# A change to a kernel

A Trainium2 kernel in raw Bass. Each change is traced through the code before it is run; then its result is given, and at the end why.

## The inputs

The reference program's inputs, by name, type and shape:

~~~text
L0_attn_x: float32 [4, 2048, 256]
L0_attn_rkv_w: float32 [1536, 256]
L0_attn_out_w: float32 [256, 512]
L0_attn_time_decay: float32 [256]
L0_attn_time_first: float32 [256]
L0_attn_time_decay_rev: float32 [256]
L0_attn_time_first_rev: float32 [256]
L0_ffn_gate_w: float32 [32, 256]
L0_ffn_gate_b: float32 [32]
L0_ffn_w1: float32 [32, 257, 1024]
L0_ffn_w2: float32 [32, 1025, 256]
L1_attn_wq: float32 [256, 256]
L1_attn_wk: float32 [256, 256]
L1_attn_wv: float32 [256, 256]
L1_ffn_router_prob: float32 [4, 512, 4]
L1_ffn_norm_w: float32 [256]
L1_ffn_norm_b: float32 [256]
L1_ffn_q_w: float32 [256, 256]
L1_ffn_q_b: float32 [256]
L1_ffn_k_w: float32 [256, 256]
L1_ffn_k_b: float32 [256]
L1_ffn_v_w: float32 [256, 256]
L1_ffn_v_b: float32 [256]
L1_ffn_o_w: float32 [256, 256]
L1_ffn_o_b: float32 [256]
~~~

## The kernel

This version passes the check below. Parts that the changes do not touch are left out, as marked.

~~~python
from contextlib import ExitStack
import concourse.bass as bass
from concourse import mybir
F32 = mybir.dt.float32
F32R = mybir.dt.float32r
ALU = mybir.AluOpType
ACT = mybir.ActivationFunctionType
AX_X = mybir.AxisListType.X
P = 128
B, T, D = 4, 2048, 256
TOK = B * T
GT = 512
J = GT // P
NG = TOK // GT
CC = D // P
EPS = 1e-5
def wait(eng, sem, value, step=None):
    if isinstance(value, int):
        if value > 0:
            eng.wait_ge(sem, value)
        return
    eng.wait_ge(sem, value)
    if step is not None:
        eng.sem_inc(step, 1)
def peeled(eng, n, body, last=False):
    body(0)
    end = n - 1 if last else n
    if end > 1:
        with eng.Fori(1, end) as i:
            body(i)
    if last:
        body(n - 1)
# ... lines 33 to 37 left out
    def __init__(self, eng, sem, per_round, step=None):
        self.eng, self.sem, self.per, self.step = eng, sem, per_round, step
# ... lines 40 to 48 left out
    def link(self, ins, apart=False):
# ... lines 50 to 53 left out
class Mem:
# ... lines 55 to 60 left out
    def sb(self, name, shape, dt=F32):
        return self.ctx.enter_context(self.nc.sbuf_tensor(f"{self.tag}_{name}", shape, dt))
    def ps(self, name, shape, dt=F32):
        return self.ctx.enter_context(self.nc.psum_tensor(f"{self.tag}_{name}", shape, dt))
    def sem(self, name):
        self.sems.append(self.nc.alloc_semaphore(name=f"{self.tag}_{name}"))
        return self.sems[-1]
def group(v, g):
    if isinstance(g, int):
        return v[g]
    n = len(v.shape)
    axes = " ".join("abcdef"[:n - 1])
    return v[bass.ds(g, 1)].rearrange(f"o {axes} -> (o a) {' '.join('abcdef'[1:n - 1])}")
# ... lines 74 to 78 left out
        ins = nc.vector.bn_stats(stats[:, j, :], src[:, j, :])
    ch.link(ins, apart=True)
    for j in range(J):
        ins = nc.vector.bn_aggr(mv[:, j, :], stats[:, j, :])
# ... lines 83 to 88 left out
        ins = nc.vector.tensor_scalar(dst[:, j, :], src[:, j, :], mv[:, j, 0:1], rstd[:, j:j + 1],
                                      ALU.subtract, ALU.mult)
    return ins
def phase_norm_x(nc, x_v, ident_d, xnT_d):
    with ExitStack() as ctx:
# ... lines 94 to 96 left out
        XT = [m.sb(f"XT{u}", [P, CC, GT]) for u in range(2)]
# ... lines 98 to 102 left out
        ident = m.sb("ident", [P, P])
        PT = [m.ps(f"PT{u}", [P, CC, GT]) for u in range(2)]
        loaded = [m.sem(f"loaded{u}") for u in range(2)]
        stored = [m.sem(f"stored{u}") for u in range(2)]
        const_ld, half_set, var_ready, rstd_ready, xn_ready = (m.sem(n) for n in (
            "const_ld", "half_set", "var_ready", "rstd_ready", "xn_ready"))
        turned, evac, dve_chain, pool_chain, dve_step, pool_step = (m.sem(n) for n in (
# ... lines 110 to 112 left out
        R = NG // 2
# ... lines 114 to 116 left out
            def body(i):
                for u in range(2):
                    wait(sp, xn_ready, 2 * i + u - 1)
                    sp.dma_start(X[u][:, :, :], group(x_v, 2 * i + u)).then_inc(loaded[u], 16)
# ... lines 121 to 124 left out
            def body(i):
                ch.start(i)
                for u in range(2):
                    g = 2 * i + u
                    wait(dve, loaded[u], 16 * i + 16)
                    ln_stats(nc, ch, X[u], stats, mv, var_ready)
                    wait(dve, rstd_ready, g + 1)
                    wait(dve, turned, g - 1)
                    ln_apply(nc, X[u], mv, rstd, XN[u]).then_inc(xn_ready, 1)
# ... lines 134 to 139 left out
            def body(i):
                ch.start(i)
                for u in range(2):
                    g = 2 * i + u
                    wait(pool, xn_ready, g)
                    wait(pool, var_ready, g + 1, pool_step)
                    ln_rstd(nc, ch, mv, veps, rstd, nhalf, rstd_ready)
# ... lines 147 to 150 left out
            def body(i):
                for u in range(2):
                    g = 2 * i + u
                    wait(pe, xn_ready, g + 1)
                    wait(pe, evac, g - 1)
                    for c in range(CC):
                        for j in range(J):
                            ins = nc.tensor.transpose(PT[u][:, c, j * P:(j + 1) * P],
                                                      XN[u][:, j, c * P:(c + 1) * P], ident[:, :])
                    ins.then_inc(turned, 1)
# ... lines 161 to 163 left out
            def body(i):
                for u in range(2):
                    g = 2 * i + u
                    wait(act, turned, g + 1)
                    wait(act, stored[u], 16 * i)
                    nc.scalar.activation(XT[u][:, :, :], PT[u][:, :, :], ACT.Copy).then_inc(evac, 1)
                    wait(act, evac, g + 1)
                    act.dma_start(group(out_v, g), XT[u][:, :, :]).then_inc(stored[u], 16)
# ... lines 172 to 174 left out
def phase_attention(nc, tag, H, DH, scale, qk_d, v_d, out_d, ident_d):
    N = B * H
    NBLK = T // P
    W = 512
    NCH = T // W
    NQ = 3 * DH
# ... lines 181 to 239 left out
    with ExitStack() as ctx:
# ... lines 241 to 250 left out
        ident = m.sb("ident", [P, P])
# ... lines 252 to 265 left out
        const_ld, preset, ring_put, ring_got, nm_ready, nmr_split, nmr_ready, mrow = (m.sem(n) for n in (
# ... lines 267 to 289 left out
        def _(sp):
            sp.dma_start(ident[:, :], ident_d).then_inc(const_ld, 16)
            sp.wait_ge(preset, NBUF)
            def load(it, s):
# ... lines 294 to 304 left out
            def m_row(it, s):
                wait(sp, nmr_ready, it + 1, sp_step)
                for h in HALVES:
                    for a in range(2):
                        row = h + NQ + a
                        sp.dma_start(QT[s % NBUF][row:row + 1, :].bitcast(F32),
                                     NMR[:, a, :].bitcast(F32)).then_inc(mrow, 16)
            def store(it, s, seq):
                if TWO:
                    wait(sp, ring_got, seq + 1, sp_step)
                    sp.dma_start(group(out_d, it), O[s % 2][:, :, :]).then_inc(ostored[s % 2], 16)
                    return
                wait(sp, norm_done, it + 1, sp_step)
                for c in range(NCH):
                    sp.dma_start(group(out_d, it)[:, c * W:(c + 1) * W],
                                 O[s % 2][c * DH:(c + 1) * DH, :]).then_inc(ostored[s % 2], 16)
# ... lines 321 to 335 left out
        def _(pool):
# ... lines 337 to 344 left out
            def m_parts(it, seq):
# ... lines 346 to 349 left out
                nc.gpsimd.tensor_tensor(NMR[:, 1, :], NMF[:, :], NMR[:, 0, :].bitcast(F32),
                                        ALU.subtract).then_inc(nmr_ready, 1)
            def add(it, s, i):
# ... lines 353 to 355 left out
                nc.gpsimd.tensor_tensor(SUM[i % 2][:, :, :], PB[:, a:a + NCH, :],
                                        PB[:, b:b + NCH, :], ALU.add).then_inc(sum_done, 1)
# ... lines 358 to 372 left out
        def _(pe):
            pe.wait_ge(const_ld, 16)
# ... lines 375 to 386 left out
            def max_turn(it, seq, r):
                wait(pe, nm_ready, it + 1)
                wait(pe, ring_got, seq - RING + 1, pe_step)
                nc.tensor.transpose(MX[r][0:NBLK, 0, 0:P], NM[:, :], ident[:, :]).then_inc(ring_put, 1)
# ... lines 391 to 407 left out
            def sums(it, s, i):
                if i == 0:
                    wait(pe, ls_ready, it)
                wait(pe, sum_done, PAIRS * it + i + 1)
                for c in range(NCH):
                    ins = nc.tensor.matmul(L[c * VW:(c + 1) * VW, :], ONES[:, :], SUM[i % 2][:, c, :],
                                           start=(i == 0), stop=(i == PAIRS - 1))
                ins.then_inc(l_done, 1)
# ... lines 416 to 427 left out
            def outputs(n, s, t):
                for kb in range(NBLK):
                    if value_step(kb) == t:
                        values(n, s, kb)
                for i in range(0 if TWO else PAIRS):
                    if sum_step(i) == t:
                        sums(n, s, i)
# ... lines 435 to 452 left out
        def _(act):
            def exps(it, s, t):
# ... lines 455 to 459 left out
                nc.scalar.activation(PB[:, t % NPB, :], SP_[(NSB * s + t) % NSR][:, :],
                                     ACT.Exp, scale=scale).then_inc(exp_done, 1)
            def put_values(it, s):
# ... lines 463 to 465 left out
                nc.scalar.activation(AVS[s % 2][:, :], AV[:, :], ACT.Copy).then_inc(avs_ready, 1)
            def put_sums(it):
                wait(act, rec_done, NCH * it)
                wait(act, l_done, PAIRS * (it + 1))
                nc.scalar.activation(LS[:, :], L[:, :], ACT.Copy).then_inc(ls_ready, 1)
# ... lines 471 to 483 left out
        def _(dve):
# ... lines 485 to 498 left out
            def normalise_turned(it, s, seq, r):
# ... lines 500 to 502 left out
                nc.vector.reciprocal(REC[s % 2][:, :, :], FO[:, :, :, DH]).then_inc(rec_done, 1)
                wait(dve, rec_done, it + 1)
                wait(dve, ostored[s % 2], 8 * NSTORE * it - 8 * NSTORE * (s % 2))
                nc.vector.tensor_tensor(out, FO[:, :, :, 0:DH],
                                        REC[s % 2][:, :, :].to_broadcast([P, W // P, NCH, DH]),
                                        ALU.mult).then_inc(ring_got, 1)
            def invert(it, s, q):
# ... lines 510 to 512 left out
                part = slice(q * W // NCH, (q + 1) * W // NCH)
                nc.vector.reciprocal(REC[s % 2][:, part], LS[:, part]).then_inc(rec_done, 1)
            def normalise(it, s):
# ... lines 516 to 518 left out
                nc.vector.tensor_tensor(O[s % 2][:, :], AVS[s % 2][:, :], REC[s % 2][:, :],
                                        ALU.mult).then_inc(norm_done, 1)
# ... lines 521 to 525 left out
            def outputs(n, s, t):
                for q in range(NCH):
                    if sum_step(PAIRS - 1) + 3 + 2 * q == t:
                        invert(n, s, q)
                if sum_step(PAIRS - 1) + 3 + 2 * NCH == t:
                    normalise(n, s)
            def window(n, s):
                for t in range(NSB):
                    tile = tile_at(t)
                    if tile and later(n, tile[0]):
                        maxima(n + tile[0], tile[1], *place(n, s, "max", tile))
                    if not TWO:
                        for unit in running(n, s, t):
                            outputs(*unit)
                    if TWO and t == OUT_STEP and (not isinstance(n, int) or n > 0):
                        normalise_turned(n - 1, s + NBUF - 1, *place(n, s, "out"))
                    if t == TURN_AT and later(n, 1):
                        take_turned(n + 1, *place(n, s, "turn"))
            rounds(dve, window)
            if TWO:
                normalise_turned(N - 1, N - 1, TAIL, TAIL % RING)
# ... lines 547 to 576 stand in the diff
        ROW = {0: 1, 1: 2, 2: 0}
        def span(dr, c):
# ... lines 579 to 733 stand in the diff
def phase_rows(nc, tag, src_kind, src, x_d, xnew_d, ident_d, post_kind, post, xn_d=None):
    E4 = T // GT
    NL = 3 if post_kind == "sliced" else 2
    H, DH = (HEADS1, DH1) if post_kind == "rope" else (HEADS2, DH2)
    with ExitStack() as ctx:
        m = Mem(nc, ctx, tag)
        X = [m.sb(f"X{u}", [P, J, D]) for u in range(2)]
        XN = [m.sb(f"XN{u}", [P, J, D]) for u in range(2)]
        TMP = m.sb("TMP", [P, J, D])
        XT = [m.sb(f"XT{u}", [P, CC, GT]) for u in range(2)]
        stats, mv, veps, rstd = ([m.sb(f"{q}{k}", [P, J] + e) for k in range(NL)]
                                 for q, e in (("stats", [6]), ("mv", [2]), ("veps", []), ("rstd", [])))
        nhalf = m.sb("nhalf", [P, J])
        ident = m.sb("ident", [P, P])
        PT = m.ps("PT", [P, CC, GT])
        if src_kind != "heads":
            PA = m.ps("PA", [P, J, D])
# ... lines 751 to 753 left out
        elif src_kind == "experts":
# ... lines 755 to 758 left out
        if post_kind == "gate":
# ... lines 760 to 762 left out
            PG = m.ps("PG", [EXPERTS, GT])
# ... lines 764 to 769 left out
        if post_kind == "rope":
# ... lines 771 to 776 left out
            PQ = m.ps("PQ", [P, GT])
        if post_kind == "sliced":
            XI = [m.sb(f"XI{u}", [P, J, D]) for u in range(2)]
            NW = m.sb("NW", [P, 2, D])
            BC = m.sb("BC", [P, 2, CC])
# ... lines 782 to 787 left out
        (const_ld, half_set, vb_set, a_done, var, rs, xnew, xn_ready, xi_ready, turned, xt,
         proj, vproj, post_done, v_done, chain, pool_chain, ro, qk_put, qk_got, hi_done,
         split_done, step, pstep, sstep, pe_step) = (m.sem(n) for n in names)
        a_ld, x_ld, x_st, n_st, l_st = ([m.sem(f"{n}{u}") for u in range(2)]
# ... lines 792 to 800 left out
        def before(b, e, k=1):
# ... lines 802 to 807 left out
        def _(sp):
            def const(dst, ap):
                sp.dma_start(dst, ap).then_inc(const_ld, 16)
# ... lines 811 to 826 left out
            def load(b, e):
# ... lines 828 to 833 left out
                elif src_kind == "experts":
                    wb = group(src[0], b)
                    sp.dma_start(A[u][:, :], wb[:, e * GT:(e + 1) * GT]).then_inc(a_ld[u], 16)
                    sp.dma_start(A2[u][:, :], group(src[1], b)).then_inc(a_ld[u], 16)
# ... lines 838 to 842 left out
                sp.dma_start(X[u][:, :, :], group(tokens(x_d), g)).then_inc(x_ld[u], 16)
            def store(b, e):
                g, u = E4 * b + e, e % 2
                wait(sp, xnew, g + 1, sstep)
                sp.dma_start(group(tokens(xnew_d), g), X[u][:, :, :]).then_inc(x_st[u], 16)
                if xn_d is not None:
                    wait(sp, xn_ready, g + 1, sstep)
                    sp.dma_start(group(tokens(xn_d), g), XN[u][:, :, :]).then_inc(n_st[u], 16)
# ... lines 851 to 867 left out
            def body(b):
                for e in range(E4):
                    load(b, e)
                    if before(b, e):
                        store(*before(b, e))
                        if before(b, e, LAG):
                            store_post(*before(b, e, LAG))
# ... lines 875 to 884 left out
        def _(pool):
# ... lines 886 to 895 left out
            def ln_scale(b, e, k):
                r = NL * (E4 * b + e) + k
                wait(pool, var, r + 1, pstep)
                nc.gpsimd.tensor_scalar(veps[k][:, :], mv[k][:, :, 1], EPS, None,
                                        ALU.add).then_inc(pool_chain, 1)
# ... lines 901 to 903 left out
            def split(b, e, ks):
                g, u = E4 * b + e, e % 2
                for k in ks:
# ... lines 907 to 911 left out
                    nc.gpsimd.tensor_tensor(LO[u][:, k, :], QF[k % 2][:, :], HI[u][:, k, :].bitcast(F32),
                                            ALU.subtract).then_inc(split_done, 1)
            def body(b):
                for e in range(E4):
                    turned_qk = before(b, e, 2) if post_kind == "rope" else None
                    ln_scale(b, e, 0)
                    if turned_qk:
                        split(*turned_qk, range(0, 2))
                    for k in range(1, NL):
                        ln_scale(b, e, k)
                    if turned_qk:
                        split(*turned_qk, range(2, 4))
# ... lines 924 to 928 left out
        def _(pe):
            pe.wait_ge(const_ld, 16 * NCONST)
# ... lines 931 to 955 left out
            def project(b, e):
                g, u = E4 * b + e, e % 2
                wait(pe, xt, g + 1)
                if post_kind == "gate":
# ... lines 960 to 963 left out
                    ins.then_inc(proj, 1)
                    return
                if post_kind == "rope":
                    for j in range(J):
# ... lines 968 to 972 left out
                        ins.then_inc(proj, 1)
# ... lines 974 to 1010 left out
            def body(b):
                for e in range(E4):
                    if e == 0 and isinstance(b, int) and b == 0:
                        source(b, e)
                    if before(b, e):
                        project(*before(b, e))
                    if following(b, e, E4):
                        source(*following(b, e, E4))
                    turn(b, e)
# ... lines 1020 to 1025 left out
        def _(act):
# ... lines 1027 to 1035 left out
            def post_act(b, e):
# ... lines 1037 to 1043 left out
                if post_kind == "sliced":
                    wait(act, l_st[u], stored_by(b, e))
                    for a in range(2):
                        wait(act, proj, 2 * g + a + 1)
                        for c in range(CC):
                            nc.scalar.activation(HI[u][:, 2 * a + c, :], PO[a][:, c, :], ACT.Identity,
                                                 bias=BC[:, a, c:c + 1]).then_inc(hi_done, 1)
# ... lines 1051 to 1065 left out
            def body(b):
                for e in range(E4):
                    if before(b, e):
                        post_act(*before(b, e))
                    copy_turned(b, e)
# ... lines 1071 to 1178 left out
def phase_experts(nc, lg_d, xn_d, w1_d, w2_d, pick_d, ident_d, w_d, o_d):
# ... lines 1180 to 1184 left out
    with ExitStack() as ctx:
# ... lines 1186 to 1202 left out
        OS = m.sb("OS", [P, EG, D])
        ident = m.sb("ident", [P, P])
# ... lines 1205 to 1214 left out
        w1_ld, w2_ld, x_ld = ([m.sem(f"{n}{u}") for u in range(2)] for n in ("w1_ld", "w2_ld", "x_ld"))
# ... lines 1216 to 1219 left out
        def part(v, eg, k):
# ... lines 1221 to 1224 left out
        def _(sp):
# ... lines 1226 to 1231 left out
            def load(eg, u):
                wait(sp, h_put, eg - 1, sp_step)
                for k in range(4):
                    sp.dma_start(W1[u][:, k, :, :], part(w1_v, eg, k)).then_inc(w1_ld[u], 16)
                wait(sp, o_put, eg - 1, sp_step)
                for k in range(4):
                    sp.dma_start(W2[u][:, k, :, :], part(w2_v, eg, k)).then_inc(w2_ld[u], 16)
            for eg in range(2):
                load(eg, eg)
            for b in range(2, B):
                sp.wait_ge(xb_used, b - 1)
                sp.dma_start(XB[b % 2][:, :, :], xb_v[b]).then_inc(x_ld[b % 2], 16)
# ... lines 1244 to 1255 left out
        def _(dve):
# ... lines 1257 to 1260 left out
            nc.vector.reciprocal(rtotal[:, :], total[:, :]).then_inc(soft, 1)
            dve.wait_ge(soft, 1)
            nc.vector.tensor_scalar(LG[:, :], LG[:, :], rtotal[:, 0:1], None, ALU.mult).then_inc(soft, 1)
# ... lines 1264 to 1268 left out
            nc.vector.tensor_tensor(LG[:, :], LG[:, :], RP[:, :], ALU.subtract).then_inc(w_done, 1)
# ... lines 1270 to 1277 left out
            dve.wait_ge(const_ld, 64)
            def round_(eg):
# ... lines 1280 to 1290 left out
                for k in range(4):
                    dst = OS[32 * k:32 * k + B, eg, :] if isinstance(eg, int) else \
                        OS[32 * k:32 * k + B, bass.ds(eg, 1), :].rearrange("p a d -> p (a d)")
                    nc.vector.tensor_copy(dst, PO[32 * k:32 * k + B, 0:D]).then_inc(o_got, 1)
# ... lines 1295 to 1309 left out
        def _(pe):
            pe.wait_ge(const_ld, 64)
# ... lines 1312 to 1320 left out
            for b in range(B):
                pe.wait_ge(x_ld[b % 2], 16 * (b // 2 + 1))
# ... lines 1323 to 1354 left out
            def body(i):
                for u in range(2):
                    round_(2 * i + u, u, i)
            peeled(pe, EG // 2, body)
def phase_out(nc, ao_d, ow_d, ob_d, xl_d, x_d, out_d):
    E4 = T // GT
    with ExitStack() as ctx:
# ... lines 1362 to 1374 left out
        (const_ld, half_set, a_done, summed, chain, var, rs, xnew,
         pool_chain, step, pstep, sstep, pe_step) = (m.sem(n) for n in names)
        a_ld, x_ld, z_ld, x_st = ([m.sem(f"{n}{u}") for u in range(2)] for n in ("a_ld", "x_ld", "z_ld", "x_st"))
# ... lines 1378 to 1381 left out
        def _(sp):
            for dst, ap in ((OW[:, :, :], ow_d.rearrange("(c p) n -> p c n", p=P)),
                            (OB[:, :], ob_d.partition_broadcast(P))):
                sp.dma_start(dst, ap).then_inc(const_ld, 16)
            def load(b, e):
                g, u = E4 * b + e, e % 2
                ab = group(ao_d.rearrange("(b c h) d t -> b (h d) c t", b=B, c=CC), b)
                wait(sp, a_done, g - 1, sstep)
                sp.dma_start(AT[u][:, :, :], ab[:, :, e * GT:(e + 1) * GT]).then_inc(a_ld[u], 16)
                wait(sp, xnew, g - 1, sstep)
                sp.dma_start(Z[u][:, :, :], group(tokens(xl_d), g)).then_inc(z_ld[u], 16)
                wait(sp, x_st[u], nth(b, e) - 16, sstep)
                sp.dma_start(X[u][:, :, :], group(tokens(x_d), g)).then_inc(x_ld[u], 16)
            def body(b):
                for e in range(E4):
                    load(b, e)
# ... lines 1398 to 1401 left out
        def _(pe):
            pe.wait_ge(const_ld, 32)
            def body(b):
                for e in range(E4):
                    g, u, mm = E4 * b + e, e % 2, D >> e
                    chunks = [(c, min(P, mm - c * P)) for c in range(CC) if mm > c * P]
                    wait(pe, a_ld[u], nth(b, e), pe_step)
                    wait(pe, summed, g, pe_step)
                    for j in range(J):
                        for c, k in chunks:
                            ins = nc.tensor.matmul(PA[:, j, 0:mm], AT[u][0:k, c, j * P:(j + 1) * P], OW[0:k, c, 0:mm],
                                                   start=(c == 0), stop=(c == len(chunks) - 1))
                    ins.then_inc(a_done, 1)
            peeled(pe, B, body)
        @block.scalar
        def _(act):
            def body(b):
                for e in range(E4):
                    g, u = E4 * b + e, e % 2
                    if e > 0 or not isinstance(b, int) or b > 0:
                        store(g - 1, 1 - u)
            def store(g, u):
                wait(act, xnew, g + 1)
                act.dma_start(group(tokens(out_d), g), X[u][:, :, :]).then_inc(x_st[u], 16)
# ... lines 1426 to 1428 left out
        def _(pool):
            nc.gpsimd.memset(nhalf[:, :], -0.5).then_inc(half_set, 1)
            pool.wait_ge(half_set, 1)
            def body(b):
                for e in range(E4):
                    g = E4 * b + e
                    wait(pool, var, g + 1, pstep)
                    nc.gpsimd.tensor_scalar(veps[:, :], mv[:, :, 1], EPS, None, ALU.add).then_inc(pool_chain, 1)
                    wait(pool, pool_chain, g + 1)
                    nc.gpsimd.tensor_tensor(rstd[:, :], veps[:, :], nhalf[:, :], ALU.pow).then_inc(rs, 1)
            peeled(pool, B, body)
        @block.vector
        def _(dve):
            ch = Chain(dve, chain, 3 * E4, step)
            dve.wait_ge(const_ld, 32)
            def body(b):
                ch.start(b)
                for e in range(E4):
                    g, u, mm = E4 * b + e, e % 2, D >> e
                    wait(dve, z_ld[u], nth(b, e))
                    ch.link(nc.vector.tensor_tensor(Z[u][:, :, 0:mm], Z[u][:, :, 0:mm],
                                                    OB[:, 0:mm].unsqueeze(1).to_broadcast([P, J, mm]), ALU.add))
                    wait(dve, a_done, g + 1)
                    nc.vector.tensor_tensor(Z[u][:, :, 0:mm], Z[u][:, :, 0:mm], PA[:, :, 0:mm],
                                            ALU.add).then_inc(summed, 1)
                    wait(dve, summed, g + 1, step)
# ... lines 1455 to 1457 left out
                    wait(dve, x_ld[u], nth(b, e))
                    nc.vector.tensor_tensor(X[u][:, :, :], X[u][:, :, :], TMP[:, :, :], ALU.add).then_inc(xnew, 1)
                ch.end()
            peeled(dve, B, body)
def sandwich(nc, d, out_d):
    def dram(name, shape):
        return nc.dram_tensor(name, shape, F32, kind="Internal").ap()
    xnT = dram("xnT", [CC, P, TOK])
    ycat = dram("ycat", [2 * CC, P, TOK])
    x1, xn2, x2, x3, xl = (dram(n, [TOK, D]) for n in ("x1", "xn2", "x2", "x3", "xl"))
    logits, routed = (dram(n, [B, EXPERTS, T]) for n in ("logits", "routed"))
    expert_out = dram("expert_out", [B, EXPERTS, D])
    qk1 = dram("qk1", [2, 2, B * HEADS1, DH1, T])
    v1 = dram("v1", [B * HEADS1, P, T // P, 32])
    ao1 = dram("ao1", [B * HEADS1, P, T // P, DH1])
    qk2 = dram("qk2", [2, 2, B * HEADS2, DH2, T])
    v2 = dram("v2", [B * HEADS2, P, T // P, 32])
# ... lines 1475 to 1481 stand in the diff
    phase_rows(nc, "r4", "experts", (routed, expert_out), x1, x2, ident, "rope", (d["wqkv1"], d["rope"], qk1, v1))
    phase_attention(nc, "at1", HEADS1, DH1, 1.0, qk1, v1, ao1, ident)
    phase_rows(nc, "r6", "heads", (ao1,), x2, x3, ident,
               "sliced", (d["wqkv2"], d["bias2"], d["norm_w"], d["norm_b"], qk2, v2), xn_d=xl)
    phase_attention(nc, "at2", HEADS2, DH2, D ** -0.5, qk2, v2, ao2, ident)
    phase_out(nc, ao2, d["o_w"], d["o_b"], xl, x3, out_d)
def kernel(**inputs):
    import numpy as _np
    import concourse.bacc as _bacc
    from concourse.bass_utils import run_bass_kernel_spmd as _run
    a = {k: _np.asarray(v) for k, v in inputs.items()}
    def columns(name):
        return _np.stack([a[name], a[name + "_rev"]]).reshape(2 * CC, P).T
    def selector(dh):
        width = 32 if dh + 1 <= 32 else 64
        return (_np.arange(P)[:, None] % width == _np.arange(dh + 1)[None, :]).astype(_np.float32)
    freq = (1.0 / 10000.0 ** (_np.arange(0, DH1, 2, dtype=_np.float32) / DH1)).astype(_np.float32)
    angle = _np.outer(_np.arange(T, dtype=_np.float32), freq)
    rope = _np.stack([_np.cos(angle), _np.sin(angle)], 1)
    rope = _np.stack([rope * DH1 ** -0.5, rope], 2).reshape(T // P, P, 2, 2, DH1 // 2)
    arrays = {
        "x": a["L0_attn_x"].reshape(TOK, D),
        "rkv_w": a["L0_attn_rkv_w"].T,
        "decay": columns("L0_attn_time_decay"),
        "first": columns("L0_attn_time_first"),
        "out_w": a["L0_attn_out_w"].T,
        "gate_w": a["L0_ffn_gate_w"].T,
# ... lines 1509 to 1511 left out
        "wqkv1": _np.concatenate([a["L1_attn_wq"].T, a["L1_attn_wk"].T, a["L1_attn_wv"].T], 1),
        "wqkv2": _np.concatenate([a["L1_ffn_q_w"].T, a["L1_ffn_k_w"].T, a["L1_ffn_v_w"].T], 1),
# ... lines 1514 to 1531 left out
    result = _run(nc, [feed], core_ids=[0]).results[0]["out_0"]
    return result.reshape(B, T, D)
~~~

## The check

Each version is built for the chip and then run in the instruction-level simulator with its race detector on. The run must end, and the outputs must be finite and agree with the reference within bounds. A version can fail by a data race, a semaphore race, a deadlock, NaN or inf, wrong values, a read of memory that it has not written, or a refusal by the build. The simulator fills memory that was never written with NaN and refuses most reads of bytes that still belong to an earlier tile.

## Change 1, to the kernel above

~~~diff
--- before.py
+++ after.py
@@ -547,30 +547,31 @@
             else:
                 for t in range(NSB, 2 * NSB):
                     outputs(N - 1, N - 1, t)
-def phase_wkv(nc, xnT_d, wT_d, decay_d, first_d, ycat_d):
+def phase_wkv(nc, xnT_d, wT_d, decay_d, first_d, ident_d, ycat_d):
     TC = 1024
     UNITS = [(dr, h, c) for dr in range(2) for h in range(CC) for c in range(T // TC)]
     NU = len(UNITS)
+    R_MAX = 2.0 ** 50
     with ExitStack() as ctx:
         m = Mem(nc, ctx, "wkv")
+        def pair(name, width=TC):
+            return [m.sb(f"{name}{u}", [P, width]) for u in range(2)]
         WT = m.sb("WT", [P, CC, 6 * D])
-        XT = m.sb("XT", [P, CC, T])
-        K, V, R = ([m.sb(f"{q}{u}", [P, TC]) for u in range(4)] for q in "KVR")
-        MN, NUM, DEN = ([m.sb(f"{q}{u}", [P, TC + 1]) for u in range(2)] for q in ("MN", "NUM", "DEN"))
-        E1S, E2S, E1, E2, EV, T2, Y = ([m.sb(f"{q}{u}", [P, TC]) for u in range(2)]
-                                       for q in ("E1S", "E2S", "E1", "E2", "EV", "T2", "Y"))
-        T1 = m.sb("T1", [P, TC])
-        T3 = m.sb("T3", [P, TC])
-        decay = m.sb("decay", [P, 2 * CC])
-        w = m.sb("w", [P, 2 * CC])
-        u_ = m.sb("u", [P, 2 * CC])
+        XT = [m.sb(f"XT{u}", [P, CC, T]) for u in range(2)]
+        V, ER, DL, E1S, E2S, E1, E2, EV, T2, T1, PD, G, Y = (pair(q) for q in (
+            "V", "ER", "DL", "E1S", "E2S", "E1", "E2", "EV", "T2", "T1", "PD", "G", "Y"))
+        MN, NUM, DEN = (pair(q, TC + 1) for q in ("MN", "NUM", "DEN"))
+        decay, w, u_, nc_ = (m.sb(q, [P, 2 * CC]) for q in ("decay", "w", "u", "nc"))
+        ident = m.sb("ident", [P, P])
         PQ = [m.ps(f"PQ{q}", [P, TC]) for q in range(3)]
-        const_ld, x_ld, w_exp, w_ready, proj, evac, mscan, dd = (m.sem(n) for n in (
-            "const_ld", "x_ld", "w_exp", "w_ready", "proj", "evac", "mscan", "dd"))
-        pd, relu, ex, pv, beta, chain, stored0, stored1, step = (m.sem(n) for n in (
-            "pd", "relu", "ex", "pv", "beta", "chain", "stored0", "stored1", "step"))
-        stored = [stored0, stored1]
-        mrec = m.sem("recip")
+        NP = m.ps("NP", [P, TC])
+        const_ld, x_ld, w_exp, w_ready, proj, v_got, r_got, mscan, dd, relu, ex = (m.sem(n) for n in (
+            "const_ld", "x_ld", "w_exp", "w_ready", "proj", "v_got", "r_got", "mscan", "dd", "relu", "ex"))
+        pv, carry, num_done, den_done, t1_done, t3_done, d_done, er_min, p_done, n_put, lnd, g_done, y_done = (
+            m.sem(n) for n in ("pv", "carry", "num_done", "den_done", "t1_done", "t3_done", "d_done", "er_min",
+                               "p_done", "n_put", "lnd", "g_done", "y_done"))
+        stored = [m.sem(f"stored{u}") for u in range(2)]
+        step = m.sem("step")
         x_v = xnT_d.rearrange("c p (b t) -> b p c t", t=T)
         y_v = ycat_d.rearrange("q p (b t) -> b q p t", t=T)
         block = ctx.enter_context(nc.Block())
@@ -579,155 +580,205 @@
             return c * TC if dr == 0 else T - (c + 1) * TC
         def timed(ap, dr):
             return ap if dr == 0 else ap[:, ::-1]
+        def back(b, n, k):
+            if n >= k:
+                return b, n - k
+            return None if isinstance(b, int) and b == 0 else (b - 1, NU + n - k)
+        def after(b, n, k):
+            if n + k < NU:
+                return b, n + k
+            return None if isinstance(b, int) and b == B - 1 else (b + 1, n + k - NU)
         @block.sync
         def _(sp):
             sp.dma_start(WT[:, :, :], wT_d.rearrange("(c p) m -> p c m", p=P)).then_inc(const_ld, 16)
             sp.dma_start(decay[:, :], decay_d).then_inc(const_ld, 16)
             sp.dma_start(u_[:, :], first_d).then_inc(const_ld, 16)
+            sp.dma_start(ident[:, :], ident_d).then_inc(const_ld, 16)
+            def load(b):
+                sp.dma_start(XT[b % 2][:, :, :], x_v[b]).then_inc(x_ld, 16)
             def store(b, n):
                 dr, h, c = UNITS[n]
-                yb = group(y_v, b)
-                wait(sp, beta, NU * b + n + 1)
-                sp.dma_start(yb[dr * CC + h, :, span(dr, c):span(dr, c) + TC],
+                wait(sp, y_done, NU * b + n + 1)
+                sp.dma_start(y_v[b][dr * CC + h, :, span(dr, c):span(dr, c) + TC],
                              Y[n % 2][:, :]).then_inc(stored[n % 2], 16)
-            def body(b):
-                wait(sp, proj, 3 * NU * b)
-                sp.dma_start(XT[:, :, :], group(x_v, b)).then_inc(x_ld, 16)
-                if not isinstance(b, int) or b > 0:
-                    store(b - 1, NU - 1)
-                for n in range(NU - 1):
+            load(0)
+            for b in range(B):
+                for n in range(NU):
+                    if n == 0 and b + 1 < B:
+                        wait(sp, proj, 3 * NU * b)
+                        load(b + 1)
                     store(b, n)
-            peeled(sp, B, body)
-            store(B - 1, NU - 1)
             for s in stored:
                 sp.wait_ge(s, 16 * B * NU // 2)
         @block.tensor
         def _(pe):
-            pe.wait_ge(const_ld, 48)
-            def body(b):
-                wait(pe, x_ld, 16 * b + 16)
-                for n, (dr, h, c) in enumerate(UNITS):
-                    g = NU * b + n
-                    for q in range(3):
-                        row = (dr * 3 + ROW[q]) * D + h * P
-                        wait(pe, evac, 3 * g + q - 2)
-                        for tt in range(TC // 512):
-                            t0 = span(dr, c) + tt * 512
-                            for cc in range(CC):
-                                ins = nc.tensor.matmul(PQ[q][:, tt * 512:(tt + 1) * 512],
-                                                       WT[:, cc, row:row + P], XT[:, cc, t0:t0 + 512],
-                                                       start=(cc == 0), stop=(cc == CC - 1))
-                        ins.then_inc(proj, 1)
-            peeled(pe, B, body)
+            pe.wait_ge(const_ld, 64)
+            def project(b, n):
+                dr, h, c = UNITS[n]
+                g = NU * b + n
+                if n == 0:
+                    wait(pe, x_ld, 16 * (b + 1))
+                for q, free in enumerate((dd, v_got, r_got)):
+                    row = (dr * 3 + ROW[q]) * D + h * P
+                    wait(pe, free, g)
+                    for tt in range(TC // 512):
+                        t0 = span(dr, c) + tt * 512
+                        for cc in range(CC):
+                            ins = nc.tensor.matmul(PQ[q][:, tt * 512:(tt + 1) * 512],
+                                                   WT[:, cc, row:row + P], XT[b % 2][:, cc, t0:t0 + 512],
+                                                   start=(cc == 0), stop=(cc == CC - 1))
+                    ins.then_inc(proj, 1)
+            def numerator(b, n):
+                g, s = NU * b + n, n % 2
+                wait(pe, y_done, g)
+                wait(pe, pv, 2 * g + 2)
+                wait(pe, t1_done, g + 1)
+                for tt in range(TC // 512):
+                    t = slice(tt * 512, (tt + 1) * 512)
+                    for k, part in enumerate((T2, T1)):
+                        ins = nc.tensor.matmul(NP[:, t], ident[:, :], part[s][:, t], start=(k == 0), stop=(k == 1))
+                ins.then_inc(n_put, 1)
+            project(0, 0)
+            for b in range(B):
+                for n in range(NU):
+                    if after(b, n, 1):
+                        project(*after(b, n, 1))
+                    if back(b, n, 1):
+                        numerator(*back(b, n, 1))
+            numerator(B - 1, NU - 1)
         @block.scalar
         def _(act):
-            act.wait_ge(const_ld, 48)
+            act.wait_ge(const_ld, 64)
+            nc.scalar.preload_act_table_set("natural_log_exp_and_others")
             nc.scalar.activation(w[:, :], decay[:, :], ACT.Exp).then_inc(w_exp, 1)
-            act.wait_ge(w_ready, 1)
-            def body(b):
-                for n, (dr, h, c) in enumerate(UNITS):
-                    g = NU * b + n
-                    s = n % 2
-                    wait(act, beta, g - 3)
-                    for q, (dst, f) in enumerate(((K, ACT.Copy), (V, ACT.Copy), (R, ACT.Sigmoid))):
-                        wait(act, proj, 3 * g + q + 1)
-                        nc.scalar.activation(timed(dst[n % 4][:, :], dr), PQ[q][:, :], f).then_inc(evac, 1)
-                    j = dr * CC + h
-                    wait(act, dd, g + 1)
-                    wait(act, pd, 3 * g + 3)
-                    nc.scalar.activation(E1S[s][:, :], E1S[s][:, :], ACT.Exp, bias=w[:, j:j + 1]).then_inc(ex, 1)
-                    nc.scalar.activation(E2S[s][:, :], E2S[s][:, :], ACT.Exp).then_inc(ex, 1)
-                    nc.scalar.activation(E1[s][:, :], E1[s][:, :], ACT.Relu).then_inc(relu, 1)
-                    nc.scalar.activation(E2[s][:, :], E2[s][:, :], ACT.Exp).then_inc(ex, 1)
-                    wait(act, relu, g + 1)
-                    nc.scalar.activation(E1[s][:, :], E1[s][:, :], ACT.Exp, scale=-1.0).then_inc(ex, 1)
-            peeled(act, B, body)
+            act.wait_ge(w_ready, 2)
+            def weights(b, n):
+                dr, h, c = UNITS[n]
+                g, s, j = NU * b + n, n % 2, dr * CC + h
+                wait(act, pv, 2 * (g - 1))
+                wait(act, proj, 3 * g + 2)
+                nc.scalar.activation(timed(V[s][:, :], dr), PQ[1][:, :], ACT.Copy).then_inc(v_got, 1)
+                wait(act, p_done, g - 1)
+                wait(act, proj, 3 * g + 3)
+                nc.scalar.activation(timed(ER[s][:, :], dr), PQ[2][:, :], ACT.Exp, scale=-1.0).then_inc(r_got, 1)
+                wait(act, dd, g + 1)
+                nc.scalar.activation(E1S[s][:, :], DL[s][:, :], ACT.Relu).then_inc(relu, 1)
+                nc.scalar.activation(E2S[s][:, :], DL[s][:, :], ACT.Relu, scale=-1.0).then_inc(relu, 1)
+                nc.scalar.activation(E2[s][:, :], DL[s][:, :], ACT.Relu, bias=nc_[:, j:j + 1],
+                                     scale=-1.0).then_inc(relu, 1)
+                wait(act, relu, 3 * g + 1)
+                nc.scalar.activation(E1S[s][:, :], E1S[s][:, :], ACT.Exp, scale=-1.0).then_inc(ex, 1)
+                wait(act, relu, 3 * g + 2)
+                nc.scalar.activation(E2S[s][:, :], E2S[s][:, :], ACT.Exp, scale=-1.0).then_inc(ex, 1)
+                wait(act, relu, 3 * g + 3)
+                nc.scalar.activation(E2[s][:, :], E2[s][:, :], ACT.Exp, scale=-1.0).then_inc(ex, 1)
+                nc.scalar.activation(E1[s][:, :], DL[s][:, :], ACT.Exp, bias=nc_[:, j:j + 1],
+                                     scale=-1.0).then_inc(ex, 1)
+            def gain(b, n):
+                g, s = NU * b + n, n % 2
+                wait(act, p_done, g + 1)
+                nc.scalar.activation(PD[s][:, :], PD[s][:, :], ACT.Ln).then_inc(lnd, 1)
+                wait(act, y_done, g - 1)
+                wait(act, lnd, g + 1)
+                nc.scalar.activation(G[s][:, :], PD[s][:, :], ACT.Exp, scale=-1.0).then_inc(g_done, 1)
+            for b in range(B):
+                for n in range(NU):
+                    weights(b, n)
+                    if back(b, n, 1):
+                        gain(*back(b, n, 1))
+            gain(B - 1, NU - 1)
         @block.gpsimd
         def _(pool):
-            def body(b):
-                for n, (dr, h, c) in enumerate(UNITS):
-                    g = NU * b + n
-                    s = n % 2
-                    wait(pool, beta, g - 1)
-                    wait(pool, mscan, g + 1)
-                    nc.gpsimd.tensor_tensor(E1S[s][:, :], MN[s][:, 0:TC], MN[s][:, 1:TC + 1],
-                                            ALU.subtract).then_inc(pd, 1)
-                    nc.gpsimd.tensor_tensor(E2S[s][:, :], K[n % 4][:, :], MN[s][:, 1:TC + 1],
-                                            ALU.subtract).then_inc(pd, 1)
-                    wait(pool, dd, g + 1, step)
-                    nc.gpsimd.tensor_scalar(E2[s][:, :], E1[s][:, :], 0.0, None, ALU.min).then_inc(pd, 1)
-                    wait(pool, ex, 4 * g + 2)
-                    nc.gpsimd.tensor_tensor(EV[s][:, :], E2S[s][:, :], V[n % 4][:, :],
-                                            ALU.mult).then_inc(pv, 1)
-                    wait(pool, ex, 4 * g + 3)
-                    nc.gpsimd.tensor_tensor(T2[s][:, :], E2[s][:, :], V[n % 4][:, :],
-                                            ALU.mult).then_inc(pv, 1)
-            peeled(pool, B, body)
+            for g in range(B * NU):
+                s = g % 2
+                wait(pool, p_done, g - 1)
+                wait(pool, v_got, g + 1)
+                wait(pool, ex, 4 * g + 2)
+                nc.gpsimd.tensor_tensor(EV[s][:, :], E2S[s][:, :], V[s][:, :], ALU.mult).then_inc(pv, 1)
+                wait(pool, n_put, g - 1)
+                wait(pool, ex, 4 * g + 3)
+                nc.gpsimd.tensor_tensor(T2[s][:, :], E2[s][:, :], V[s][:, :], ALU.mult).then_inc(pv, 1)
         @block.vector
         def _(dve):
+            dve.wait_ge(const_ld, 64)
             dve.wait_ge(w_exp, 1)
             nc.vector.tensor_scalar(w[:, :], w[:, :], -1.0, None, ALU.mult).then_inc(w_ready, 1)
             dve.wait_ge(w_ready, 1)
-            LINKS = 10
+            nc.vector.scalar_tensor_tensor(out=nc_[:, :], in0=w[:, :], scalar=-1.0, in1=u_[:, :], op0=ALU.mult,
+                                           op1=ALU.subtract).then_inc(w_ready, 1)
+            def state(tile, g, n, init):
+                if UNITS[n][2] == 0:
+                    return nc.vector.memset(tile[g % 2][:, 0:1], init)
+                return nc.vector.tensor_copy(tile[g % 2][:, 0:1], tile[1 - g % 2][:, TC:TC + 1])
             def alpha(b, n):
                 dr, h, c = UNITS[n]
                 j, s, g = dr * CC + h, n % 2, NU * b + n
-                base = 0 if isinstance(b, int) and g == 0 else LINKS * g - 9
-                if c == 0:
-                    nc.vector.memset(MN[s][:, 0:1], -1e38).then_inc(chain, 1)
-                else:
-                    nc.vector.tensor_copy(MN[s][:, 0:1], MN[1 - s][:, TC:TC + 1]).then_inc(chain, 1)
-                wait(dve, evac, 3 * g + 1)
-                wait(dve, chain, base + 1)
+                state(MN, g, n, -1e38).then_inc(carry, 1)
+                wait(dve, proj, 3 * g + 1)
+                wait(dve, carry, 3 * g + 1)
                 nc.vector.tensor_tensor_scan(MN[s][:, 1:TC + 1], w[:, j:j + 1].to_broadcast([P, TC]),
-                                             K[n % 4][:, :], MN[s][:, 0:1], ALU.add, ALU.max).then_inc(mscan, 1)
+                                             timed(PQ[0][:, :], dr), MN[s][:, 0:1], ALU.add,
+                                             ALU.max).then_inc(mscan, 1)
+                state(NUM, g, n, 0.0).then_inc(carry, 1)
+                state(DEN, g, n, 0.0).then_inc(carry, 1)
+                wait(dve, ex, 4 * (g - 1))
                 wait(dve, mscan, g + 1)
-                nc.vector.scalar_tensor_tensor(out=E1[s][:, :], in0=K[n % 4][:, :], scalar=u_[:, j:j + 1],
-                                               in1=MN[s][:, 0:TC], op0=ALU.add, op1=ALU.subtract).then_inc(dd, 1)
-            def outputs(b, n):
+                nc.vector.scalar_tensor_tensor(out=DL[s][:, :], in0=timed(PQ[0][:, :], dr), scalar=w[:, j:j + 1],
+                                               in1=MN[s][:, 0:TC], op0=ALU.subtract,
+                                               op1=ALU.subtract).then_inc(dd, 1)
+            def sums(b, n):
+                s, g = n % 2, NU * b + n
+                wait(dve, carry, 3 * g + 3)
+                wait(dve, pv, 2 * g + 1)
+                nc.vector.tensor_tensor_scan(NUM[s][:, 1:TC + 1], E1S[s][:, :], EV[s][:, :], NUM[s][:, 0:1],
+                                             ALU.mult, ALU.add).then_inc(num_done, 1)
+                wait(dve, ex, 4 * g + 4)
+                nc.vector.tensor_tensor_scan(DEN[s][:, 1:TC + 1], E1S[s][:, :], E2S[s][:, :], DEN[s][:, 0:1],
+                                             ALU.mult, ALU.add).then_inc(den_done, 1)
+                wait(dve, n_put, g - 1)
+                wait(dve, num_done, g + 1)
+                nc.vector.scalar_tensor_tensor(out=T1[s][:, :], in0=E1[s][:, :], scalar=1.0, in1=NUM[s][:, 0:TC],
+                                               op0=ALU.min, op1=ALU.mult).then_inc(t1_done, 1)
+                wait(dve, lnd, g - 1)
+                wait(dve, g_done, g - 1)
+                wait(dve, den_done, g + 1)
+                nc.vector.scalar_tensor_tensor(out=PD[s][:, :], in0=E1[s][:, :], scalar=1.0, in1=DEN[s][:, 0:TC],
+                                               op0=ALU.min, op1=ALU.mult).then_inc(t3_done, 1)
+            def limit(b, n):
+                s, g = n % 2, NU * b + n
+                wait(dve, r_got, g + 1)
+                nc.vector.tensor_scalar(ER[s][:, :], ER[s][:, :], R_MAX, None, ALU.min).then_inc(er_min, 1)
+            def denominator(b, n):
+                s, g = n % 2, NU * b + n
+                wait(dve, t3_done, g + 1)
+                nc.vector.tensor_tensor(PD[s][:, :], PD[s][:, :], E2[s][:, :], ALU.add).then_inc(d_done, 1)
+                wait(dve, er_min, g + 1)
+                wait(dve, d_done, g + 1)
+                nc.vector.scalar_tensor_tensor(out=PD[s][:, :], in0=ER[s][:, :], scalar=1.0, in1=PD[s][:, :],
+                                               op0=ALU.add, op1=ALU.mult).then_inc(p_done, 1)
+            def result(b, n):
                 dr, h, c = UNITS[n]
                 s, g = n % 2, NU * b + n
-                base = LINKS * g + 2 if not (isinstance(b, int) and g == NU * B - 1) else LINKS * g + 1
-                if c == 0:
-                    nc.vector.memset(NUM[s][:, 0:1], 0.0).then_inc(chain, 1)
-                    nc.vector.memset(DEN[s][:, 0:1], 0.0).then_inc(chain, 1)
-                else:
-                    nc.vector.tensor_copy(NUM[s][:, 0:1], NUM[1 - s][:, TC:TC + 1]).then_inc(chain, 1)
-                    nc.vector.tensor_copy(DEN[s][:, 0:1], DEN[1 - s][:, TC:TC + 1]).then_inc(chain, 1)
-                wait(dve, chain, base + 2)
-                wait(dve, pv, 2 * g + 1)
-                nc.vector.tensor_tensor_scan(NUM[s][:, 1:TC + 1], E1S[s][:, :], EV[s][:, :], NUM[s][:, 0:1],
-                                             ALU.mult, ALU.add).then_inc(chain, 1)
-                nc.vector.tensor_tensor_scan(DEN[s][:, 1:TC + 1], E1S[s][:, :], E2S[s][:, :], DEN[s][:, 0:1],
-                                             ALU.mult, ALU.add).then_inc(chain, 1)
-                wait(dve, ex, 4 * g + 4)
-                wait(dve, chain, base + 3)
-                nc.vector.tensor_tensor(T1[:, :], E1[s][:, :], NUM[s][:, 0:TC], ALU.mult).then_inc(chain, 1)
-                wait(dve, chain, base + 4)
-                nc.vector.tensor_tensor(T3[:, :], E1[s][:, :], DEN[s][:, 0:TC], ALU.mult).then_inc(chain, 1)
-                wait(dve, pv, 2 * g + 2)
-                wait(dve, chain, base + 5)
-                nc.vector.tensor_tensor(T1[:, :], T1[:, :], T2[s][:, :], ALU.add).then_inc(chain, 1)
-                wait(dve, chain, base + 6)
-                nc.vector.tensor_tensor(T3[:, :], T3[:, :], E2[s][:, :], ALU.add).then_inc(chain, 1)
-                wait(dve, chain, base + 7)
-                wait(dve, evac, 3 * g + 3)
-                nc.vector.tensor_tensor(T1[:, :], T1[:, :], R[n % 4][:, :], ALU.mult).then_inc(chain, 1)
-                wait(dve, chain, base + 8)
-                nc.vector.reciprocal(T3[:, :], T3[:, :]).then_inc(mrec, 1)
-                wait(dve, mrec, g + 1)
-                wait(dve, chain, base + 9)
+                wait(dve, n_put, g + 1)
+                wait(dve, g_done, g + 1)
                 wait(dve, stored[s], 8 * NU * b + 16 * (n // 2))
-                nc.vector.tensor_tensor(timed(Y[s][:, :], dr), T1[:, :], T3[:, :], ALU.mult).then_inc(beta, 1)
-            def body(b):
+                nc.vector.tensor_tensor(timed(Y[s][:, :], dr), NP[:, :], G[s][:, :], ALU.mult).then_inc(y_done, 1)
+            for b in range(B):
                 for n in range(NU):
                     alpha(b, n)
-                    if n > 0:
-                        outputs(b, n - 1)
-                    elif not isinstance(b, int) or b > 0:
-                        outputs(b - 1, NU - 1)
-            peeled(dve, B, body)
-            outputs(B - 1, NU - 1)
+                    if back(b, n, 1):
+                        sums(*back(b, n, 1))
+                        limit(*back(b, n, 1))
+                    if back(b, n, 2):
+                        result(*back(b, n, 2))
+                    if back(b, n, 1):
+                        denominator(*back(b, n, 1))
+            last = (B - 1, NU - 1)
+            sums(*last)
+            limit(*last)
+            result(B - 1, NU - 2)
+            denominator(*last)
+            result(*last)
 EXPERTS = 32
 HEADS1, DH1 = 16, 16
 HEADS2, DH2 = 8, 32
@@ -1475,7 +1526,7 @@
     ao2 = dram("ao2", [B * HEADS2, DH2, T])
     ident = d["ident"]
     phase_norm_x(nc, tokens(d["x"]), ident, xnT)
-    phase_wkv(nc, xnT, d["rkv_w"], d["decay"], d["first"], ycat)
+    phase_wkv(nc, xnT, d["rkv_w"], d["decay"], d["first"], ident, ycat)
     phase_rows(nc, "r2", "scan", (ycat, d["out_w"]), d["x"], x1, ident,
                "gate", (d["gate_w"], d["gate_b"], logits), xn_d=xn2)
     phase_experts(nc, logits, xn2, d["w1"], d["w2"], d["pick"], ident, routed, expert_out)
~~~

### Trace

1. The hunks in order.
- Signature and setup: `ident_d` is added, `XT` becomes two slots, and K, R and T3 go. ER, DL, PD, G, `nc_`, `ident` and PSUM `NP` come in. `evac`, `beta` and `chain` are replaced by per-product semaphores.
- Helpers: `back` and `after` are added.
- sync: `load(b)` into `XT[b % 2]` on the single `x_ld`, prefetched one batch ahead.
- tensor: `project` frees its banks by `dd`, `v_got`, `r_got`; `numerator` adds T2 and T1 into `NP`.
- scalar: a table preload, `weights`, and `gain` (Ln, then Exp).
- gpsimd: only EV and T2 remain.
- vector: `alpha` reads `PQ[0]` and now also sets column 0 of NUM and DEN; then `sums`, `limit`, `denominator`, `result`.
- Caller: passes `ident`.

2. Space, in bytes per partition: WT 12288; XT 2 x 16384 = 32768; thirteen pairs of 4096 = 106496; three pairs of 4100 = 24600; four small tiles of 16 = 64; ident 512. The sum is 176728, well below the roughly 208 KiB usable. PSUM: `PQ` takes 3 x 2 banks and `NP` takes 2, which is exactly 8. Each matmul writes 512 fp32, one bank. Space closes.

3. Operands. `UNITS` has 8 entries, so g = 8b + n and n % 2 equals g % 2. The scan and the DL instruction each take one PSUM tensor, `PQ[0]`, with their other tensor in SBUF. `result` reads `NP` and `G`, again one PSUM tensor. Pool touches only V, EV, E2S, E2 and T2, all in SBUF. `ident` is counted: four DMAs give 64, and PE, ACT and DVE wait for 64. `nc_` is the second `w_ready` increment and ACT waits for 2. `nc_` = -w - u, so Exp of -DL + nc_ has the sign that the later min with 1.0 expects.

4. The input loads. The lines are `load(0)`, then at b=0, n=0: `wait(sp, proj, 3 * NU * b)` followed by `load(b + 1)`. The wait value is 3*8*0 = 0, and `wait` emits nothing for a zero. SP therefore issues `XT[0]` and `XT[1]` back to back, each with `.then_inc(x_ld, 16)`. PE's first projection waits `x_ld` for 16*(0+1) = 16.

5. Can that 16 come from anything but the first load? Each load puts 128 partitions outermost, so 16 engines each post +1. Seven or eight engines may finish both loads while others have not finished the first. The Trainium skill's page on DMA says that two DMAs in flight sharing one semaphore let a wait pass before the first has fully landed, and that the same queue gives no completion order. No wait stands between the two issues. The count of 16 can thus be met by a mix of increments while `XT[0]` is partly unwritten. This is a semaphore race on `x_ld`, and also leaves PE's read of `XT[0]` unprotected.

6. Does it repeat? For b=1, SP waits `proj` for 24 and issues load(2), again on `x_ld`. PE waits for 32 at its first projection of b=1. `proj` 24 proves that PE passed the wait for 16 and finished batch 0; it does not prove load(1) landed. At b=2 the wait is 48, and load(3) likewise stands behind `y_done` 16, which comes after that wait, so the ambiguity is at the first wait alone. The slot reuse is itself sound, since proj 24 covers every read of `XT[0]`.

7. PSUM reuse. `project(g)` overwrites `PQ[0]` after `dd` reaches g, so after DL of g-1 read it; `PQ[1]` after `v_got` g; `PQ[2]` after `r_got` g. `NP` is overwritten by `numerator(g)` after `y_done` g. Those close.

8. SBUF reuse by ACT at unit g. V[s]: `pv` 2(g-1) covers both products of g-2. ER[s]: `p_done` g-1. E1S, E2S, E2 and E1 are read by DVE in unit g-2; `p_done` g-1 follows `d_done`, `t3_done` and `den_done` of that unit, and VectorE is a strict FIFO for the earlier T1 read. PD on DVE waits `lnd` and `g_done` of g-2. G waits `y_done` g-1. These close.

9. Progress. DVE at iteration g runs alpha(g), sums(g-1), limit(g-1), result(g-2), denominator(g-1). result(g-2) needs `n_put` g-1, from numerator(g-2), which PE issues in its iteration g-1 after project(g); that project needs `dd` g, already given. Its `t1_done` g-1 came from sums(g-2), an iteration earlier. `g_done` g-1 needs `p_done` g-1, from denominator(g-2), also an iteration earlier. No cycle is found, at the first trips or at the tail, where sums(31) precedes result(30), denominator(31) and result(31).

10. The carried columns. In `alpha`, `state(NUM, g, n, 0.0)` and `state(DEN, g, n, 0.0)` run before `sums`. At g=0, c is 0, so both are memsets. At g=1, c is 1, so `nc.vector.tensor_copy(tile[g % 2][:, 0:1], tile[1 - g % 2][:, TC:TC + 1])` reads `NUM[0][:, 1024]`. Who wrote it? Only the NUM scan in sums(0), and iteration 1 calls alpha(1) first, then sums(0). The column has no writer yet. The removed code did these copies in `outputs`, after the previous unit's scan. MN is different: its scan for g-1 is in alpha(g-1), so its copy is right.

11. On later odd units the same copy takes the column left by unit g-3: at g=3, `NUM[0]` still holds unit 0's end, since sums(2) comes after alpha(3). The result is wrong even where the bytes were written. This second fault is certain on every schedule.

12. Ranking. Two faults stand. The mixed increments on `x_ld` concern PE's first `x_ld` wait in the phase, before any projection exists; both DMAs are issued with nothing between them, so the ambiguity is structural. The unwritten read of `NUM[0][:, 1024]` comes later, after unit 0's projection, scan and DL. A detector that follows increments should meet the semaphore fault first; if it accepts two same-queue DMAs as ordered, the unwritten carry read is what stops the run. The forecast is a semaphore race on `x_ld`, with the unwritten read as the close alternative.

Verdict before the run: it fails with a semaphore race (chance of passing: 2 in 100).

### Result

The version failed with a semaphore race.

~~~text
SemaphoreRace: PE (I-416) waits for semaphore $101 wkv_x_ld >= 16, which can be met by SP (I-340) (incremented it to 16) and also by SP (I-341) (incremented it to 32): on hardware the wait may pass after either.
~~~

## Trying a fix

Step 5 found it: PE I-416 waits `x_ld >= 16` on `$101`, while the loads I-340 and I-341 both increment it. Each `XT` slot needs its own semaphore. Steps 10 and 11 name a second fault, mended too: NUM and DEN carries must follow the previous unit's scans.

~~~diff
--- before.py
+++ after.py
@@ -566,6 +566,7 @@
         PQ = [m.ps(f"PQ{q}", [P, TC]) for q in range(3)]
         NP = m.ps("NP", [P, TC])
-        const_ld, x_ld, w_exp, w_ready, proj, v_got, r_got, mscan, dd, relu, ex = (m.sem(n) for n in (
-            "const_ld", "x_ld", "w_exp", "w_ready", "proj", "v_got", "r_got", "mscan", "dd", "relu", "ex"))
+        const_ld, seeded, w_exp, w_ready, proj, v_got, r_got, mscan, dd, relu, ex = (m.sem(n) for n in (
+            "const_ld", "seeded", "w_exp", "w_ready", "proj", "v_got", "r_got", "mscan", "dd", "relu", "ex"))
+        x_ld = [m.sem(f"x_ld{u}") for u in range(2)]
         pv, carry, num_done, den_done, t1_done, t3_done, d_done, er_min, p_done, n_put, lnd, g_done, y_done = (
             m.sem(n) for n in ("pv", "carry", "num_done", "den_done", "t1_done", "t3_done", "d_done", "er_min",
@@ -596,5 +597,5 @@
             sp.dma_start(ident[:, :], ident_d).then_inc(const_ld, 16)
             def load(b):
-                sp.dma_start(XT[b % 2][:, :, :], x_v[b]).then_inc(x_ld, 16)
+                sp.dma_start(XT[b % 2][:, :, :], x_v[b]).then_inc(x_ld[b % 2], 16)
             def store(b, n):
                 dr, h, c = UNITS[n]
@@ -618,5 +619,5 @@
                 g = NU * b + n
                 if n == 0:
-                    wait(pe, x_ld, 16 * (b + 1))
+                    wait(pe, x_ld[b % 2], 16 * (b // 2 + 1))
                 for q, free in enumerate((dd, v_got, r_got)):
                     row = (dr * 3 + ROW[q]) * D + h * P
@@ -716,10 +717,8 @@
                 state(MN, g, n, -1e38).then_inc(carry, 1)
                 wait(dve, proj, 3 * g + 1)
-                wait(dve, carry, 3 * g + 1)
+                wait(dve, carry, g + 1)
                 nc.vector.tensor_tensor_scan(MN[s][:, 1:TC + 1], w[:, j:j + 1].to_broadcast([P, TC]),
                                              timed(PQ[0][:, :], dr), MN[s][:, 0:1], ALU.add,
                                              ALU.max).then_inc(mscan, 1)
-                state(NUM, g, n, 0.0).then_inc(carry, 1)
-                state(DEN, g, n, 0.0).then_inc(carry, 1)
                 wait(dve, ex, 4 * (g - 1))
                 wait(dve, mscan, g + 1)
@@ -729,5 +728,7 @@
             def sums(b, n):
                 s, g = n % 2, NU * b + n
-                wait(dve, carry, 3 * g + 3)
+                state(NUM, g, n, 0.0).then_inc(seeded, 1)
+                state(DEN, g, n, 0.0).then_inc(seeded, 1)
+                wait(dve, seeded, 2 * g + 2)
                 wait(dve, pv, 2 * g + 1)
                 nc.vector.tensor_tensor_scan(NUM[s][:, 1:TC + 1], E1S[s][:, :], EV[s][:, :], NUM[s][:, 0:1],
~~~

Load 2 reuses its slot's semaphore only after `proj` 24, which follows PE's wait for 16, so each count has one source. The carries now run in `sums(g)`, after `sums(g - 1)` waited for `num_done` and `den_done` g. `carry` counts one per unit, `seeded` two. One more semaphore is allocated and tile space is unchanged. Remaining risks are an unseen ordering gap among the many new semaphores and the accuracy of the Ln and Exp gain. Chance of passing: 80 in 100.

The patched version produced NaN or inf.

~~~text
NonfiniteError: dt.float32@wkv_DL0_set:[[1024, 128], [1, 1024]]_acted has 63211 nonfinite elements, 48.226165771484375%
~~~

### A second try, on top of the first

The first fault is gone: the run now computes, and one that it hid shows. An activation reading `wkv_DL0` yields 63211 nonfinite elements. The three Relu passes cannot turn finite `DL` nonfinite. The fourth, `E1`, takes Exp of `-DL + nc_`, which is the running maximum minus k minus u; it is unbounded above and overflows fp32 past about 88. The `min` with 1.0 comes only later, on DVE. The removed code applied Relu before Exp. The change's direct Exp line likely set this off. A repair must bound the exponent first: `Relu(DL + w + u)`, then Exp with scale -1, gives the same value. `ER = exp(-r)` has the same slip, clamped only later by `limit`; it is mended by clamping r first at `-ln(2**50)`.

~~~diff
--- before.py
+++ after.py
@@ -562,5 +562,5 @@
             "V", "ER", "DL", "E1S", "E2S", "E1", "E2", "EV", "T2", "T1", "PD", "G", "Y"))
         MN, NUM, DEN = (pair(q, TC + 1) for q in ("MN", "NUM", "DEN"))
-        decay, w, u_, nc_ = (m.sb(q, [P, 2 * CC]) for q in ("decay", "w", "u", "nc"))
+        decay, w, u_, nc_, pc_, rc_ = (m.sb(q, [P, 2 * CC]) for q in ("decay", "w", "u", "nc", "pc", "rc"))
         ident = m.sb("ident", [P, P])
         PQ = [m.ps(f"PQ{q}", [P, TC]) for q in range(3)]
@@ -569,4 +569,5 @@
             "const_ld", "seeded", "w_exp", "w_ready", "proj", "v_got", "r_got", "mscan", "dd", "relu", "ex"))
         x_ld = [m.sem(f"x_ld{u}") for u in range(2)]
+        r_put = m.sem("r_put")
         pv, carry, num_done, den_done, t1_done, t3_done, d_done, er_min, p_done, n_put, lnd, g_done, y_done = (
             m.sem(n) for n in ("pv", "carry", "num_done", "den_done", "t1_done", "t3_done", "d_done", "er_min",
@@ -653,5 +654,5 @@
             nc.scalar.preload_act_table_set("natural_log_exp_and_others")
             nc.scalar.activation(w[:, :], decay[:, :], ACT.Exp).then_inc(w_exp, 1)
-            act.wait_ge(w_ready, 2)
+            act.wait_ge(w_ready, 4)
             def weights(b, n):
                 dr, h, c = UNITS[n]
@@ -662,5 +663,9 @@
                 wait(act, p_done, g - 1)
                 wait(act, proj, 3 * g + 3)
-                nc.scalar.activation(timed(ER[s][:, :], dr), PQ[2][:, :], ACT.Exp, scale=-1.0).then_inc(r_got, 1)
+                nc.scalar.activation(timed(ER[s][:, :], dr), PQ[2][:, :], ACT.Relu,
+                                     bias=rc_[:, 0:1]).then_inc(r_put, 1)
+                wait(act, r_put, g + 1)
+                nc.scalar.activation(ER[s][:, :], ER[s][:, :], ACT.Exp, bias=rc_[:, 0:1],
+                                     scale=-1.0).then_inc(r_got, 1)
                 wait(act, dd, g + 1)
                 nc.scalar.activation(E1S[s][:, :], DL[s][:, :], ACT.Relu).then_inc(relu, 1)
@@ -668,12 +673,13 @@
                 nc.scalar.activation(E2[s][:, :], DL[s][:, :], ACT.Relu, bias=nc_[:, j:j + 1],
                                      scale=-1.0).then_inc(relu, 1)
-                wait(act, relu, 3 * g + 1)
+                nc.scalar.activation(E1[s][:, :], DL[s][:, :], ACT.Relu, bias=pc_[:, j:j + 1]).then_inc(relu, 1)
+                wait(act, relu, 4 * g + 1)
                 nc.scalar.activation(E1S[s][:, :], E1S[s][:, :], ACT.Exp, scale=-1.0).then_inc(ex, 1)
-                wait(act, relu, 3 * g + 2)
+                wait(act, relu, 4 * g + 2)
                 nc.scalar.activation(E2S[s][:, :], E2S[s][:, :], ACT.Exp, scale=-1.0).then_inc(ex, 1)
-                wait(act, relu, 3 * g + 3)
+                wait(act, relu, 4 * g + 3)
                 nc.scalar.activation(E2[s][:, :], E2[s][:, :], ACT.Exp, scale=-1.0).then_inc(ex, 1)
-                nc.scalar.activation(E1[s][:, :], DL[s][:, :], ACT.Exp, bias=nc_[:, j:j + 1],
-                                     scale=-1.0).then_inc(ex, 1)
+                wait(act, relu, 4 * g + 4)
+                nc.scalar.activation(E1[s][:, :], E1[s][:, :], ACT.Exp, scale=-1.0).then_inc(ex, 1)
             def gain(b, n):
                 g, s = NU * b + n, n % 2
@@ -708,4 +714,6 @@
             nc.vector.scalar_tensor_tensor(out=nc_[:, :], in0=w[:, :], scalar=-1.0, in1=u_[:, :], op0=ALU.mult,
                                            op1=ALU.subtract).then_inc(w_ready, 1)
+            nc.vector.tensor_tensor(pc_[:, :], w[:, :], u_[:, :], ALU.add).then_inc(w_ready, 1)
+            nc.vector.memset(rc_[:, :], 34.657359).then_inc(w_ready, 1)
             def state(tile, g, n, init):
                 if UNITS[n][2] == 0:
~~~

Both Exp inputs are now bounded: `E1` by zero, `ER` by ln of `R_MAX`. `relu` counts four per unit, `ex` still four, `w_ready` four in all. `r_got` still follows the last read of `PQ[2]`, and two tiles add 32 bytes. The remaining risks are rounding of r plus 34.66, the accuracy of the Ln and Exp gain, and the possibility that `DL` itself was already nonfinite, since the message does not name the activation. Chance of passing: 64 in 100.

The patched version passed the check.

The pass confirms that the split loads, the moved carries and the bounded exponents work together; the patched version was not run on a chip. The patch cures the faults, but no run tested the carry hunks or the `ER` clamp alone. The first try's "One more semaphore is allocated" is false: it adds two. `r_got` now comes a pass after the last read of `PQ[2]`, so `r_put` could free that tile. The three Relu reads of `DL`, which the second try left alone, now pass, so `DL` was finite and the Exp into `E1` made the nonfinite values.

## Why change 1 failed

The deciding rule is in the message and in the Trainium skill's DMA page: up to 16 SDMA engines finish independently, so a later DMA's increments can fill an earlier one's count. A chip could be harmed too: PE could project from partitions of `XT[0]` that have not landed.

Before the change `XT` was one buffer, and load b waited for `proj` at 24·b, which implied that PE had passed its wait for load b−1.

The overflow follows another rule: an upper clamp placed after Exp limits only what is used later. Exp's own output can already be infinite, so where infinities are refused the bound belongs on its argument. Both readers of `E1` take the min with 1.0 first, which by arithmetic brings +inf to 1.0, so the run shows a refused intermediate value and not a wrong output.

The trace in hindsight. The forecast was right. Step 5 decided it, resting on step 4's finding that the wait between the two loads has value 0. The result settles step 12's doubt whether two loads on one queue count as ordered: they do not.

Steps 10 and 11 name a carry fault that the printed order supports. No run shows it, because the failing version stopped at the race and the first try moved the copies. In the patched version `sums(g)` makes them, after `sums(g - 1)` has waited for both scans.

Step 12's "Two faults stand" is too few. Step 3 checked the sign of `E1`'s exponent against the later min with 1.0, but not its size, and so missed the overflow that the second run brought out.

To carry over. Where two DMAs raise one semaphore, as when a single buffer becomes a prefetched pair, check whether a wait can be met by increments of both in flight. Evaluate the separating wait at each trip: at the first its value may be 0 and emit nothing, and later it may by itself cover only an older load, as `proj` 24 does in step 6, so count the issuer's other waits too, as the `y_done` wait there. When a clamp moves from before Exp to after it, check the range of the argument as well as its sign.
